# A change to a kernel

A Trainium2 kernel in raw Bass. Each change is traced through the code before it is run; then its result is given, and at the end why.

## The inputs

From the reference program:

~~~python
kernel_name = 'mk_adj_ffn_d1_adj_256_2352ec'
_drawn_inputs = setup_inputs
def setup_inputs(seed: int = 0):
    np.random.seed(seed)
    _w = jnp.asarray
    def _rec_inputs():
        import jax
        import jax.numpy as jnp
        _gk = jax.random.key(seed)
        x = -0.0005207 + 1.001 * jax.random.normal(jax.random.fold_in(_gk, 1), (64, 256, 256), jnp.float32)
        _a = jax.random.bernoulli(jax.random.fold_in(_gk, 2), 0.015625, (256, 256))
        adj = _a.astype(jnp.int32)
        return x, adj
    x, adj = _rec_inputs()
    def _L0_gnn_setup():
        import jax, jax.numpy as jnp
        import numpy as np
        B, N, IN_F = (8, 1024, 256)
        N_H, D_F = (4, 64)
        NEG_SLOPE = 0.2
        key = jax.random.key(seed)
        k1, k2, k3, k4 = jax.random.split(key, 4)
        h = jax.random.normal(k1, (B, N, IN_F), dtype=jnp.float32)
        adj = jax.random.randint(k2, (N, N), 0, 2, dtype=jnp.int32)
        W = jax.random.normal(k3, (IN_F, N_H * D_F), dtype=jnp.float32) * IN_F ** (-0.5)
        a = jax.random.normal(k4, (N_H, 2 * D_F), dtype=jnp.float32) * D_F ** (-0.5)
        return {'h': h, 'adj': adj, 'W': W, 'a': a}
    _L0_gnn_all = _L0_gnn_setup()
    _L0_gnn_in = {k: v for k, v in _L0_gnn_all.items() if k in ('W', 'a', )}
    del _L0_gnn_all
    def _L0_ffn_setup():
        import jax, jax.numpy as jnp
        import numpy as np
        C = 256
        EPS = 1e-05
        N_ITERS = 30
        def _layernorm(x, w, bias):
            mu = jnp.mean(x, axis=-1, keepdims=True)
            var = jnp.mean(jnp.square(x - mu), axis=-1, keepdims=True)
            return (x - mu) * jax.lax.rsqrt(var + EPS) * w + bias
        key = jax.random.key(seed)
        kx, kw, kb, klw, klb = jax.random.split(key, 5)
        x = jax.random.normal(kx, (8, 2048, C), dtype=jnp.float32)
        bound = 1.0 / np.sqrt(C)
        W = jax.random.uniform(kw, (C, C), minval=-bound, maxval=bound, dtype=jnp.float32)
        b = jax.random.uniform(kb, (C,), minval=-bound, maxval=bound, dtype=jnp.float32)
        ln_w = jnp.ones((C,), dtype=jnp.float32)
        ln_b = jnp.zeros((C,), dtype=jnp.float32)
        return {'x': x, 'ln_w': ln_w, 'ln_b': ln_b, 'W': W, 'b': b}
    _L0_ffn_all = _L0_ffn_setup()
    _L0_ffn_in = {k: v for k, v in _L0_ffn_all.items() if k in ('ln_w', 'ln_b', 'W', 'b', )}
    del _L0_ffn_all
    return {
        "x": x,
        "adj": adj,
        "L0_gnn_W": _L0_gnn_in["W"],
        "L0_gnn_a": _L0_gnn_in["a"],
        "L0_ffn_ln_w": _L0_ffn_in["ln_w"],
        "L0_ffn_ln_b": _L0_ffn_in["ln_b"],
        "L0_ffn_W": _L0_ffn_in["W"],
        "L0_ffn_b": _L0_ffn_in["b"],
    }
def setup_inputs(seed=0):
    import zlib
    import numpy as np
    out = dict(_drawn_inputs(seed))
    spreads = {'L0_ffn_ln_w': (1.0, 0.2), 'L0_ffn_ln_b': (0.0, 0.1)}
    factors = {}
    for name, (base, spread) in spreads.items():
        noise = np.random.default_rng([zlib.crc32(name.encode()), seed]).standard_normal(out[name].shape)
        drawn = base * np.exp(spread * noise) if base else spread * noise
        out[name] = jnp.asarray(drawn.astype(out[name].dtype))
    for name, factor in factors.items():
        out[name] = (out[name] * factor).astype(out[name].dtype)
    return out
~~~

## The kernel

This version passes the check below. Parts that the changes do not touch are left out, as marked.

~~~python
import concourse.bass as bass
import concourse.mybir as mybir
from contextlib import ExitStack
import numpy as np
F32 = mybir.dt.float32
F32R = mybir.dt.float32r
I32 = mybir.dt.int32
ALU = mybir.AluOpType
ACT = mybir.ActivationFunctionType
AX = mybir.AxisListType
P = 128
B, N, C = 64, 256, 256
HEADS, DH = 4, 64
NB = N // P
CB = C // P
EPS = 1e-5
SLOPE = 0.2
STEPS = 30
GAIN = 100.0
MASKED = -1e30
GBODY = 4
HBODY = NB * GBODY
HALVES = NB * B
SD = 2 * HEADS
# ... lines 25 to 41 stand in the diff
        slot(k, s - k * body, lambda l, s=s: 0 <= s - l < total)
    with eng.Fori(peeled, stop) as k:
        for j in range(body):
            slot(k, j, lambda l: True)
    for s in range(stop * body, total + high):
        slot(stop, s - stop * body, lambda l, s=s: 0 <= s - l < total)
def build(nc, x, adj, gnn_w, gnn_a, ln_w, ln_b, ffn_w, ffn_b, x1, out):
    ctx = ExitStack()
    with ctx:
        def sb(name, shape, dt=F32):
            return ctx.enter_context(nc.sbuf_tensor(name, shape, dt))
        def sem(name):
            return ctx.enter_context(nc.semaphore(name))
        ident = sb("ident", [P, P])
        avg = sb("avg", [P, P])
        exponent = sb("exponent", [P, 8])
        eps_t = sb("eps_t", [P, 8])
        gain_t = sb("gain_t", [P, 8])
# ... lines 60 to 62 left out
        adj_i = sb("adj_i", [P, NB, N], I32)
        mask = sb("mask", [P, NB, N])
        edge = sb("edge", [P, NB, N])
        has_edge = sb("has_edge", [P, NB])
        head_rows = sb("head_rows", [16, HEADS])
        w_raw = sb("w_raw", [P, CB, C])
# ... lines 69 to 74 stand in the diff
        b_bc = sb("b_bc", [P, C])
        c_sum = sb("c_sum", [P, C])
        c_bc = sb("c_bc", [P, C])
        xin = sb("xin", [P, 2, NB, C])
        xres = sb("xres", [P, 2, NB, C])
        g_st = sb("g_st", [P, 2, NB, 6])
        g_mv = sb("g_mv", [P, 2, NB, 2])
        g_ve = sb("g_ve", [P, 2, NB])
# ... lines 83 to 113 stand in the diff
        ps_e = ps[:, 3:5, :]
        ps_o = ps[:, 5, :]
        ps_et = ps[:, 6:8, :]
        s_in = sem("weights_loaded")
        s_id = sem("ident_ready")
        s_set = sem("setup_dve")
# ... lines 120 to 123 left out
        s_xres = [sem(f"xres_loaded{r}") for r in range(2)]
# ... lines 125 to 148 left out
        s_rcp = sem("rcp_ready")
        s_rn = sem("rnorm_ready")
        s_att = sem("att_ready")
        s_neg = sem("neg_ready")
# ... lines 153 to 165 stand in the diff
        f_g = sem("silu_done")
# ... lines 167 to 172 stand in the diff
        def graph(t, k, j):
# ... lines 174 to 180 stand in the diff
            sp.dma_start(a_bc[:], gnn_a.rearrange("h (two d) -> h two d", two=2).unsqueeze(0)
                         .to_broadcast([P, HEADS, 2, DH])).then_inc(s_in, 16)
            sp.dma_start(adj_i[:], adj.rearrange("(i p) j -> p i j", p=P)).then_inc(s_in, 16)
            sp.dma_start(w_raw[:], ffn_w.rearrange("(k p) c -> p k c", p=P)).then_inc(s_in, 16)
            sp.dma_start(b_bc[:], ffn_b.unsqueeze(0).to_broadcast([P, C])).then_inc(s_in, 16)
            sp.dma_start(lnw[:], ln_w.rearrange("(k p) -> p k", p=P),
                         allow_slow_non_contiguous=True).then_inc(s_in, 16)
# ... lines 188 to 200 stand in the diff
                if live(1):
                    g, r = j - 1, (j - 1) % 2
# ... lines 203 to 221 stand in the diff
            nc.gpsimd.memset(head_rows[:], 0.0).then_inc(s_id, 1)
            pool.wait_ge(s_id, 2)
            nc.gpsimd.affine_select(out=ident[:], in_=ident[:], compare_op=ALU.not_equal, fill=1.0, base=0,
                                    pattern=[[-1, P]], channel_multiplier=1).then_inc(s_id, 1)
            for q in range(4):
                pool.wait_ge(s_id, 3 + q)
                nc.gpsimd.affine_select(out=head_rows[:], in_=head_rows[:], compare_op=ALU.not_equal,
                                        fill=1.0, base=-HEADS * q, pattern=[[-1, HEADS]],
                                        channel_multiplier=1).then_inc(s_id, 1)
            nc.gpsimd.memset(exponent[:], -0.5).then_inc(s_id, 1)
            nc.gpsimd.memset(eps_t[:], EPS).then_inc(s_id, 1)
            nc.gpsimd.memset(gain_t[:], GAIN).then_inc(s_id, 1)
# ... lines 234 to 241 stand in the diff
                                            ALU.add).then_inc(s_gve, 1)
# ... lines 243 to 250 stand in the diff
                    for h in range(HEADS):
# ... lines 252 to 280 stand in the diff
            pe.wait_ge(s_in, 7 * 16)
            for a in range(CB):
                for k in range(CB):
                    last = nc.tensor.transpose(ps[:, 0, k * C + a * P:k * C + (a + 1) * P],
                                               w_raw[:, a, k * P:(k + 1) * P], ident[:])
            last.then_inc(s_wt, 1)
            pe.wait_ge(s_set, 3)
# ... lines 288 to 290 left out
            for k in range(CB):
                last = nc.tensor.matmul(ps[:, 2, 0:C], lnb_wide[:, k], w_t[:, k], start=(k == 0),
                                        stop=(k == CB - 1))
            last.then_inc(s_cv, 1)
# ... lines 295 to 302 stand in the diff
                    for c in range(CB):
                        for i in range(NB):
# ... lines 305 to 312 stand in the diff
                    for i in range(NB):
                        for c in range(CB):
# ... lines 315 to 322 stand in the diff
                    for i in range(NB):
                        for side in range(2):
                            last = nc.tensor.transpose(ps_t[0:16, side * N + i * P:side * N + (i + 1) * P],
                                                       sd[:, i, 4 * side:4 * side + 4], ident[:])
                    last.then_inc(s_lrp, 1)
                if live(1):
                    s, r = j - 1, (j - 1) % 2
                    pe.wait_ge(s_exp, k * HBODY + s + 1)
                    freed(pe, s_et, k * HBODY + s)
                    for h in range(HEADS):
                        for jb in range(NB):
                            col = (h % 2) * N + jb * P
# ... lines 335 to 337 left out
                if live(2):
                    s = j - 2
                    r, i, g4 = s % 2, s % NB, (s // NB) % GBODY
                    pe.wait_ge(s_et, k * HBODY + s + 1)
# ... lines 342 to 348 left out
                if live(-1):
# ... lines 350 to 352 left out
                    pe.wait_ge(s_rh, k * GBODY + g + 1)
                    freed(pe, s_ttr, k * HBODY + s)
                    for h in range(HEADS):
                        last = nc.tensor.matmul(ps_e[:, h // 2, (h % 2) * N:(h % 2 + 1) * N],
# ... lines 357 to 407 stand in the diff
                    freed(act, s_lrp, k * GBODY + g)
# ... lines 409 to 416 stand in the diff
                    freed(act, s_rh, k * GBODY + g - 1)
                    nc.scalar.activation(lr[:, r], ps_t[0:16].rearrange("p (a n) -> p a n", a=2),
                                         ACT.Copy).then_inc(s_lr, 1)
                if live(1):
                    s, r = j - 1, (j - 1) % 2
                    act.wait_ge(s_te, k * HBODY + s + 1)
                    freed(act, s_o, k * HBODY + s - 1)
                    nc.scalar.activation(ets[:, r].rearrange("p (a h) i n -> p a (h i n)", a=2), ps_et[:],
                                         ACT.Copy).then_inc(s_et, 1)
                if live(0):
                    s, r = j, j % 2
                    act.wait_ge(s_l, k * HBODY + s + 1)
                    act.wait_ge(s_nmx, k * HBODY + s + 1)
                    freed(act, s_rcp, k * HBODY + s - 3)
                    for h in range(HEADS):
# ... lines 432 to 469 stand in the diff
            done = [0]
            def step(ins):
                done[0] += 1
                ins.then_inc(s_set, 1)
                return done[0]
            dve.wait_ge(s_wt, 1)
            step(V.tensor_copy(w_t[:], ps[:, 0].rearrange("p (k c) -> p k c", k=CB)))
            dve.wait_ge(s_set, 1)
            for k in range(CB):
                last = V.tensor_scalar(w_s[:, k], w_t[:, k], lnw[:, k:k + 1], GAIN, ALU.mult, ALU.mult)
            step(last)
            dve.wait_ge(s_id, 11)
            for k in range(CB):
                last = V.tensor_scalar(lnb_wide[:, k], avg[:], 0.0, lnb[:, k:k + 1], ALU.mult, ALU.add)
            step(last)
# ... lines 485 to 491 stand in the diff
            step(V.tensor_scalar(c_bc[:], c_sum[:], GAIN, None, ALU.mult))
            for k in range(CB):
                for side in range(2):
                    n = step(V.tensor_tensor(prod[:], gw[:, k, 0:C].rearrange("p (h d) -> p h d", h=HEADS),
                                             a_bc[:, :, side], ALU.mult))
                    dve.wait_ge(s_set, n)
                    n = step(V.tensor_reduce(gw[:, k, C + HEADS * side:C + HEADS * (side + 1)], prod[:], AX.X,
                                             ALU.add))
                    dve.wait_ge(s_set, n)
            step(V.tensor_scalar(mask[:], adj_i[:], 0.0, MASKED, ALU.is_equal, ALU.mult))
            n = step(V.tensor_scalar(edge[:], adj_i[:], 0.0, None, ALU.not_equal))
            dve.wait_ge(s_set, n)
# ... lines 504 to 506 left out
            def slot(k, j, live):
                first = isinstance(k, int) and k == 0
                g0, h0 = k * GBODY, k * HBODY
                if live(0):
                    s, r = j, j % 2
                    dve.wait_ge(s_e, h0 + s + 1)
                    freed(dve, s_te, h0 + s - 1)
                    freed(dve, s_mxl, h0 + s - 1)
                    dve.sem_inc(passed["dve"], 1)
                    for h in range(HEADS):
                        last = V.tensor_tensor_reduce(out=em[:, r, h],
                                                      in0=ps_e[:, h // 2, (h % 2) * N:(h % 2 + 1) * N],
                                                      in1=mask[:, s % NB], scale=1.0, scalar=-3e38,
                                                      op0=ALU.add, op1=ALU.max, accum_out=mx[:, r, h:h + 1])
                    last.then_inc(s_ttr, 1)
                if live(3):
                    s = j - 3
# ... lines 524 to 530 stand in the diff
                                    ALU.mult).then_inc(s_att, 1)
                if live(0):
                    s, r = j, j % 2
                    dve.wait_ge(s_ttr, h0 + s + 1)
                    V.scalar_tensor_tensor(mxl[:, r], mx[:, r], SLOPE, mx[:, r], ALU.mult,
                                           ALU.max).then_inc(s_mxl, 1)
                    V.scalar_tensor_tensor(em[:, r].rearrange("p h n -> p (h n)"),
                                           em[:, r].rearrange("p h n -> p (h n)"), SLOPE,
                                           em[:, r].rearrange("p h n -> p (h n)"), ALU.mult,
                                           ALU.max).then_inc(s_l, 1)
# ... lines 541 to 562 stand in the diff
                    for i in range(NB):
                        last = V.bn_stats(g_st[:, r, i], xin[:, r, i])
                    last.then_inc(s_gbn, 1)
                    dve.wait_ge(s_gbn, g0 + g + 1)
                    dve.sem_inc(passed["dve"], 1)
# ... lines 568 to 575 stand in the diff
                    for i in range(NB):
# ... lines 577 to 584 stand in the diff
                                    sd[:, :, 0:8:6], ALU.subtract).then_inc(s_sdl, 1)
                if live(1):
                    s = j - 1
                    dve.wait_ge(s_exp, h0 + s + 1)
                    freed(dve, s_rn, h0 + s - 1)
                    V.reciprocal(rcp[:, s % 2], rs[:, s % 4]).then_inc(s_rcp, 1)
                    dve.wait_ge(s_rcp, h0 + s + 1)
                    freed(dve, s_att, h0 + s - 3)
                    V.tensor_scalar(rnorm[:, s % 4], rcp[:, s % 2], has_edge[:, s % NB:s % NB + 1], None,
                                    ALU.mult).then_inc(s_rn, 1)
                if live(7) and j % 2 == 1:
# ... lines 596 to 652 stand in the diff
    nc = bacc.Bacc("TRN2", target_bir_lowering=False, num_devices=1)
    names = ["x", "adj", "L0_gnn_W", "L0_gnn_a", "L0_ffn_ln_w", "L0_ffn_ln_b", "L0_ffn_W", "L0_ffn_b"]
    arrays, args = {}, []
# ... lines 656 to 661 left out
    x1 = nc.dram_tensor("x1_scratch", (ROWS, C), F32, kind="Internal").ap()
# ... lines 663 to 666 left out
~~~

## The check

Each version is built for the chip and then run in the instruction-level simulator with its race detector on. The run must end, and the outputs must be finite and agree with the reference within bounds. A version can fail by a data race, a semaphore race, a deadlock, NaN or inf, wrong values, a read of memory that it has not written, or a refusal by the build. The simulator fills memory that was never written with NaN and refuses most reads of bytes that still belong to an earlier tile.

## Change 1, to the kernel above

~~~diff
--- before.py
+++ after.py
@@ -25,17 +25,17 @@
 UT = 4
 UNITS = 8
 UF = UT * C
+HT = UT // 2
 ROWS = B * N
 BATCHES = ROWS // (P * UT * UNITS)
-SLOTS = STEPS * UNITS
-NORMS = SLOTS + UNITS
-SETUP_STEPS = 3 + 3 + 4 * CB + 4
+SLOTS = BATCHES * STEPS * UNITS
+SETUP_STEPS = 3 + 5 + 4 * CB + 4
 def freed(eng, sem, count):
     if not (isinstance(count, int) and count <= 0):
         eng.wait_ge(sem, count)
 def scan_slots(eng, total, body, lags, slot, peeled=1):
     low, high = min(lags), max(lags)
-    assert high <= body
+    assert high <= peeled * body
     stop = (total + low) // body if low < 0 else total // body
     for s in range(low, peeled * body):
         k = max(s, 0) // body
@@ -69,6 +69,8 @@
         w_t = sb("w_t", [P, CB, C])
         w_s = sb("w_s", [P, CB, C])
         w_c = sb("w_c", [P, CB, C])
+        w_hi = sb("w_hi", [P, CB, C], F32R)
+        w_lo = sb("w_lo", [P, CB, C], F32R)
         lnw = sb("lnw", [P, CB])
         lnb = sb("lnb", [P, CB])
         lnb_wide = sb("lnb_wide", [P, CB, P])
@@ -83,31 +85,40 @@
         g_rstd = sb("g_rstd", [P, 2, NB])
         hn = sb("hn", [P, 2, NB, C])
         hnt = sb("hnt", [P, 2, CB, N])
-        wh = sb("wh", [P, GBODY, NB, C])
         sd = sb("sd", [P, NB, 8, 4])
         lr = sb("lr", [16, 2, 2, N], F32R)
         rh = sb("rh", [16, 2, HEADS, N], F32R)
-        em = sb("em", [P, 2, HEADS, N])
         mx = sb("mx", [P, 2, HEADS])
         mxl = sb("mxl", [P, 2, HEADS])
         nmx = sb("nmx", [P, 2, HEADS])
         rs = sb("rs", [P, 4, HEADS])
         rcp = sb("rcp", [P, 2, HEADS])
         rnorm = sb("rnorm", [P, 4, HEADS])
-        ets = sb("ets", [P, 2, HEADS, NB, P])
-        att = sb("att", [P, GBODY, NB, C])
         neg = sb("neg", [P, 2, NB, C])
-        x1_sb = sb("x1_sb", [P, UNITS, UF])
+        x_st = sb("x_st", [P, 2, NB, 6])
+        x_mv2 = sb("x_mv2", [P, 2, NB, 2])
+        x_ve = sb("x_ve", [P, 2, NB])
+        x_rs = sb("x_rs", [P, 2, NB])
+        x_mv = sb("x_mv", [P, HALVES, 2])
+        x_rstd = sb("x_rstd", [P, HALVES])
+        x1_sb = sb("x1_sb", [P, 2, UNITS, UF])
         st = sb("st", [P, UNITS, UT, 6])
         mv = sb("mv", [P, UNITS, UT, 2])
         ve = sb("ve", [P, UNITS, UT])
         rstd = sb("rstd", [P, UNITS, UT])
-        rstd_g = sb("rstd_g", [P, UNITS, UT])
         state = sb("state", [P, UNITS, UF])
+        flat = state[:, :, :].rearrange("p u f -> p (u f)")
+        Q = UNITS * UF // 4
+        wh = flat[:, 0:Q].rearrange("p (g i c) -> p g i c", g=GBODY, i=NB)
+        em = flat[:, Q:2 * Q].rearrange("p (r h n) -> p r h n", r=2, h=HEADS)
+        ets = flat[:, 2 * Q:3 * Q].rearrange("p (r h i n) -> p r h i n", r=2, h=HEADS, i=NB)
+        att = flat[:, 3 * Q:4 * Q].rearrange("p (g i c) -> p g i c", g=GBODY, i=NB)
         TR = 4
         th = sb("th", [P, TR, UF])
         GR = 4
-        gts = sb("gts", [P, GR, CB, UT * P])
+        g_f = sb("g_f", [P, GR, CB, HT * P])
+        g_hi = sb("g_hi", [P, GR, CB, HT * P], F32R)
+        g_lo = sb("g_lo", [P, GR, CB, HT * P], F32R)
         ps = ctx.enter_context(nc.psum_tensor("ps", [P, 8, 512], F32))
         ps_t = ps[:, 0, :]
         ps_wh = ps[:, 1:3, 0:C + SD]
@@ -153,13 +164,19 @@
         s_ex = sem("elu_exp")
         s_el = sem("elu_sum")
         s_x1 = sem("x1_ready")
-        f_ld = [sem(f"f_loaded{u}") for u in range(UNITS)]
+        s_xbn = sem("x1_bn")
+        s_xmv = sem("x1_meanvar")
+        s_xve = sem("x1_ve")
+        s_xmc = sem("x1_mean_copied")
+        s_xrs = sem("x1_rstd")
+        s_xrg = sem("x1_rstd_gain")
+        f_ld = [[sem(f"f_loaded{p}_{u}") for u in range(UNITS)] for p in range(2)]
         f_st = [sem(f"f_stored{u}") for u in range(UNITS)]
         f_bn = sem("f_bn")
         f_mv = sem("f_meanvar")
         f_ve = sem("f_ve")
         f_rs = sem("f_rstd")
-        f_rg = sem("f_rstd_gain")
+        f_lo = sem("g_lo_ready")
         f_z = sem("state_ready")
         f_t = sem("tanh_done")
         f_u = sem("sum_done")
@@ -167,6 +184,7 @@
         f_tp = sem("g_transposed")
         f_tc = sem("gt_copied")
         f_mm = sem("product_done")
+        f_end = sem("last_state")
         f_out = sem("out_ready")
         passed = {e: sem(f"passed_{e}") for e in ("sp", "dve")}
         block = ctx.enter_context(nc.Block())
@@ -174,7 +192,9 @@
             g = k * GBODY + j
             return t.rearrange("(g i p) c -> g p i c", i=NB, p=P)[g]
         def unit(t, b, u):
-            return t.rearrange("(b u p t) c -> b u p (t c)", u=UNITS, p=P, t=UT)[b, u]
+            return t.rearrange("(b u t p) c -> b u p t c", u=UNITS, p=P, t=UT)[b, u]
+        def tiles(t, buf, u):
+            return t[:, buf, u].rearrange("p (t c) -> p t c", t=UT)
         @block.sync
         def _(sp):
             sp.dma_start(gw[:, :, 0:C], gnn_w.rearrange("(k p) c -> p k c", p=P)).then_inc(s_in, 16)
@@ -188,13 +208,15 @@
             sp.dma_start(lnb[:], ln_b.rearrange("(k p) -> p k", p=P),
                          allow_slow_non_contiguous=True).then_inc(s_in, 16)
             def slot(k, j, live):
-                if live(-6):
-                    g, r = j + 6, j % 2
+                if live(-7):
+                    g, r = j + 7, (j + 7) % 2
                     freed(sp, s_hn, k * GBODY + g - 1)
                     sp.sem_inc(passed["sp"], 1)
                     sp.dma_start(xin[:, r], graph(x, k, g)).then_inc(s_xin[r], 16)
                 if live(0):
                     g, r = j, j % 2
+                    freed(sp, s_xmv, k * GBODY + g - 1)
+                    sp.sem_inc(passed["sp"], 1)
                     freed(sp, s_x1st[r], 16 * (2 * k + g // 2))
                     sp.sem_inc(passed["sp"], 1)
                     sp.dma_start(xres[:, r], graph(x, k, g)).then_inc(s_xres[r], 16)
@@ -203,19 +225,21 @@
                     sp.wait_ge(s_x1, k * GBODY + g + 1)
                     sp.sem_inc(passed["sp"], 1)
                     sp.dma_start(graph(x1, k, g), xres[:, r]).then_inc(s_x1st[r], 16)
-            scan_slots(sp, B, GBODY, (-6, 0, 1), slot, peeled=2)
+            scan_slots(sp, B, GBODY, (-7, 0, 1), slot, peeled=2)
             for r in range(2):
                 sp.wait_ge(s_x1st[r], 16 * (B // 2))
-            with sp.Fori(0, BATCHES) as b:
-                for u in range(UNITS):
-                    sp.dma_start(x1_sb[:, u], unit(x1, b, u)).then_inc(f_ld[u], 16)
-                for u in range(UNITS):
-                    sp.wait_ge(f_out, b * UNITS + u + 1)
-                    sp.sem_inc(passed["sp"], 1)
-                    sp.dma_start(unit(out, b, u), x1_sb[:, u]).then_inc(f_st[u], 16)
-                for u in range(UNITS):
-                    sp.wait_ge(f_st[u], b * 16 + 16)
-                    sp.sem_inc(passed["sp"], 1)
+            for b in range(BATCHES + 1):
+                if b < BATCHES:
+                    for u in range(UNITS):
+                        if b >= 2:
+                            sp.wait_ge(f_st[u], 16 * (b - 1))
+                        sp.dma_start(tiles(x1_sb, b % 2, u), unit(x1, b, u)).then_inc(f_ld[b % 2][u], 16)
+                if b >= 1:
+                    for u in range(UNITS):
+                        sp.wait_ge(f_out, (b - 1) * UNITS + u + 1)
+                        sp.dma_start(unit(out, b - 1, u), tiles(x1_sb, (b - 1) % 2, u)).then_inc(f_st[u], 16)
+            for u in range(UNITS):
+                sp.wait_ge(f_st[u], 16 * BATCHES)
         @block.gpsimd
         def _(pool):
             nc.gpsimd.memset(ident[:], 0.0).then_inc(s_id, 1)
@@ -234,8 +258,8 @@
             nc.gpsimd.memset(avg[:], 1.0 / C).then_inc(s_id, 1)
             pool.wait_ge(s_id, 11)
             def slot(k, j, live):
-                if live(-6) and j % 2 == 0:
-                    g = (j + 6) // 2
+                if live(-7) and j % 2 == 1:
+                    g = (j + 7) // 2
                     r = g % 2
                     pool.wait_ge(s_gmv, k * GBODY + g + 1)
                     nc.gpsimd.tensor_tensor(g_ve[:, r], g_mv[:, r, :, 1], eps_t[:, 0:NB],
@@ -243,8 +267,26 @@
                     pool.wait_ge(s_gve, k * GBODY + g + 1)
                     nc.gpsimd.tensor_tensor(g_rstd[:, r], g_ve[:, r], exponent[:, 0:NB],
                                             ALU.pow).then_inc(s_grs, 1)
-                if live(-1) and j % 2 == 1:
-                    g = (j + 1) // 2
+                if live(6) and j % 2 == 0:
+                    g = (j - 6) // 2
+                    r = g % 2
+                    pool.wait_ge(s_neg, k * GBODY + g + 1)
+                    pool.wait_ge(s_xres[r], 16 * (2 * k + g // 2 + 1))
+                    nc.gpsimd.tensor_tensor(xres[:, r], xres[:, r], neg[:, r], ALU.add).then_inc(s_el, 1)
+                if live(8) and j % 2 == 0:
+                    g = (j - 8) // 2
+                    r = g % 2
+                    pool.wait_ge(s_xmv, k * GBODY + g + 1)
+                    nc.gpsimd.tensor_tensor(x_ve[:, r], x_mv2[:, r, :, 1], eps_t[:, 0:NB],
+                                            ALU.add).then_inc(s_xve, 1)
+                    pool.wait_ge(s_xve, k * GBODY + g + 1)
+                    nc.gpsimd.tensor_tensor(x_rs[:, r], x_ve[:, r], exponent[:, 0:NB],
+                                            ALU.pow).then_inc(s_xrs, 1)
+                    pool.wait_ge(s_xrs, k * GBODY + g + 1)
+                    nc.gpsimd.tensor_tensor(x_rstd[:, bass.ds(k * HBODY + 2 * g, NB)], x_rs[:, r],
+                                            gain_t[:, 0:NB], ALU.mult).then_inc(s_xrg, 1)
+                if live(-2) and j % 2 == 0:
+                    g = (j + 2) // 2
                     r = g % 2
                     pool.wait_ge(s_lr, k * GBODY + g + 1)
                     freed(pool, s_e, k * HBODY + 2 * g - 2)
@@ -252,29 +294,20 @@
                         last = nc.gpsimd.tensor_tensor(rh[:, r, h], lr[:, r, 1].bitcast(F32),
                                                        head_rows[:, h:h + 1].to_broadcast([16, N]), ALU.mult)
                     last.then_inc(s_rh, 1)
-            scan_slots(pool, HALVES, HBODY, (-6, -1), slot, peeled=2)
-            with pool.Fori(0, BATCHES) as b:
-                n0 = b * NORMS
-                s0 = b * SLOTS
-                def power(n, u):
+            scan_slots(pool, HALVES, HBODY, (-7, -2, 6, 8), slot, peeled=2)
+            def slot(k, j, live):
+                if live(0):
+                    u = j % UNITS
+                    pool.wait_ge(f_t, k * UNITS + j + 1)
+                    nc.gpsimd.tensor_tensor(state[:, u], state[:, u], th[:, j % TR], ALU.add).then_inc(f_u, 1)
+                if live(2):
+                    n, u = k * UNITS + j - 2, (j - 2) % UNITS
                     pool.wait_ge(f_mv, n + 1)
                     nc.gpsimd.tensor_tensor(ve[:, u], mv[:, u, :, 1], eps_t[:, 0:UT], ALU.add).then_inc(f_ve, 1)
                     pool.wait_ge(f_ve, n + 1)
                     nc.gpsimd.tensor_tensor(rstd[:, u], ve[:, u], exponent[:, 0:UT],
                                             ALU.pow).then_inc(f_rs, 1)
-                for u in range(UNITS):
-                    power(n0 + u, u)
-                    pool.wait_ge(f_rs, n0 + u + 1)
-                    nc.gpsimd.tensor_tensor(rstd_g[:, u], rstd[:, u], gain_t[:, 0:UT], ALU.mult).then_inc(f_rg, 1)
-                def slot(k, j, live):
-                    if live(0):
-                        u = j % UNITS
-                        pool.wait_ge(f_t, s0 + k * UNITS + j + 1)
-                        nc.gpsimd.tensor_tensor(state[:, u], state[:, u], th[:, j % TR],
-                                                ALU.add).then_inc(f_u, 1)
-                    if live(2):
-                        power(n0 + UNITS + k * UNITS + j - 2, (j - 2) % UNITS)
-                scan_slots(pool, SLOTS, UNITS, (0, 2), slot)
+            scan_slots(pool, SLOTS, UNITS, (0, 2), slot)
         @block.tensor
         def _(pe):
             pe.wait_ge(s_id, 11)
@@ -295,8 +328,8 @@
             pe.wait_ge(s_set, SETUP_STEPS)
             def slot(k, j, live):
                 first = isinstance(k, int) and k == 0
-                if live(-4) and j % 2 == 0:
-                    g = (j + 4) // 2
+                if live(-5) and j % 2 == 1:
+                    g = (j + 5) // 2
                     r = g % 2
                     pe.wait_ge(s_hn, k * GBODY + g + 1)
                     freed(pe, s_lr, k * GBODY + g - 1)
@@ -305,8 +338,8 @@
                             last = nc.tensor.transpose(ps_t[:, c * N + i * P:c * N + (i + 1) * P],
                                                        hn[:, r, i, c * P:(c + 1) * P], ident[:])
                     last.then_inc(s_hnp, 1)
-                if live(-3) and j % 2 == 1:
-                    g = (j + 3) // 2
+                if live(-4) and j % 2 == 0:
+                    g = (j + 4) // 2
                     r = g % 2
                     pe.wait_ge(s_hnt, k * GBODY + g + 1)
                     freed(pe, s_sdl, k * GBODY + g)
@@ -315,8 +348,8 @@
                             last = nc.tensor.matmul(ps_wh[:, i], hnt[:, r, c, i * P:(i + 1) * P], gw[:, c],
                                                     start=(c == 0), stop=(c == CB - 1))
                     last.then_inc(s_wh, 1)
-                if live(-1) and j % 2 == 1:
-                    g = (j + 1) // 2
+                if live(-2) and j % 2 == 0:
+                    g = (j + 2) // 2
                     pe.wait_ge(s_sdl, k * GBODY + g + 1)
                     if not (isinstance(k, int) and k * GBODY + g + 2 > B):
                         pe.wait_ge(s_hnt, k * GBODY + g + 2)
@@ -357,51 +390,50 @@
                                                 lr[:, r, 0, i * P:(i + 1) * P], rh[:, r, h],
                                                 start=True, stop=True)
                     last.then_inc(s_e, 1)
-            scan_slots(pe, HALVES, HBODY, (-4, -3, -2, -1, 1, 2), slot, peeled=2)
-            with pe.Fori(0, BATCHES) as b:
-                s0 = b * SLOTS
-                n0 = b * NORMS
-                def slot(k, j, live):
-                    first = isinstance(k, int) and k == 0
-                    m0 = s0 + k * UNITS
-                    if live(1):
-                        m = j - 1
-                        q = (m % 2) * 2
-                        pe.wait_ge(f_g, m0 + m + 1)
-                        if not (first and m < 2):
-                            pe.wait_ge(f_tc, m0 + m - 1)
+            scan_slots(pe, HALVES, HBODY, (-5, -4, -2, -1, 1, 2), slot, peeled=2)
+            def slot(k, j, live):
+                m0 = k * UNITS
+                if live(1):
+                    m = j - 1
+                    q = (m % 2) * 2
+                    pe.wait_ge(f_g, m0 + m + 1)
+                    freed(pe, f_lo, m0 + m - 1)
+                    for c in range(CB):
+                        for t in range(UT):
+                            last = nc.tensor.transpose(ps[:, q + c, t * P:(t + 1) * P],
+                                                       state[:, m % UNITS, t * C + c * P:t * C + (c + 1) * P],
+                                                       ident[:])
+                    last.then_inc(f_tp, 1)
+                if live(3):
+                    m = j - 3
+                    q, r = 4 + (m % 2) * 2, m % GR
+                    pe.wait_ge(f_tc, m0 + m + 1)
+                    freed(pe, f_z, m0 + UNITS + m - 1 if not (isinstance(k, int) and m0 + m < 2) else 0)
+                    for t in range(HT):
                         for c in range(CB):
-                            for t in range(UT):
-                                last = nc.tensor.transpose(ps[:, q + c, t * P:(t + 1) * P],
-                                                           state[:, m % UNITS, t * C + c * P:t * C + (c + 1) * P],
-                                                           ident[:])
-                        last.then_inc(f_tp, 1)
-                    if live(3):
-                        m = j - 3
-                        q = 4 + (m % 2) * 2
-                        pe.wait_ge(f_tc, m0 + m + 1)
-                        if not (first and m < 2):
-                            pe.wait_ge(f_z, n0 + k * UNITS + UNITS + m - 1)
-                        for t in range(UT):
-                            for c in range(CB):
-                                last = nc.tensor.matmul(ps[:, q + t // 2, (t % 2) * C:(t % 2 + 1) * C],
-                                                        gts[:, m % GR, c, t * P:(t + 1) * P], w_c[:, c],
-                                                        start=(c == 0), stop=(c == CB - 1))
-                        last.then_inc(f_mm, 1)
-                scan_slots(pe, SLOTS, UNITS, (1, 3), slot)
+                            nc.tensor.matmul(ps[:, q + 1, t * C:(t + 1) * C], g_f[:, r, c, t * P:(t + 1) * P],
+                                             w_c[:, c], start=(c == 0), stop=(c == CB - 1))
+                    pe.wait_ge(f_lo, m0 + m + 1)
+                    for t in range(HT):
+                        parts = [(g, w, c) for c in range(CB) for g, w in ((g_hi, w_hi), (g_hi, w_lo), (g_lo, w_hi))]
+                        for n, (g, w, c) in enumerate(parts):
+                            last = nc.tensor.matmul(ps[:, q, t * C:(t + 1) * C], g[:, r, c, t * P:(t + 1) * P],
+                                                    w[:, c], start=(n == 0), stop=(n == len(parts) - 1))
+                    last.then_inc(f_mm, 1)
+            scan_slots(pe, SLOTS, UNITS, (1, 3), slot)
         @block.scalar
         def _(act):
             def slot(k, j, live):
                 first = isinstance(k, int) and k == 0
-                if live(-4) and j % 2 == 0:
-                    g = (j + 4) // 2
+                if live(-5) and j % 2 == 1:
+                    g = (j + 5) // 2
                     r = g % 2
                     act.wait_ge(s_hnp, k * GBODY + g + 1)
                     freed(act, s_wh, k * GBODY + g - 1)
                     nc.scalar.activation(hnt[:, r], ps_t.rearrange("p (c n) -> p c n", c=CB),
                                          ACT.Copy).then_inc(s_hnt, 1)
-                if live(-2) and j % 2 == 0:
-                    g = (j + 2) // 2
+                if live(-3) and j % 2 == 1:
+                    g = (j + 3) // 2
                     act.wait_ge(s_wh, k * GBODY + g + 1)
                     freed(act, s_o, k * HBODY + 2 * (g - GBODY) + 2)
                     nc.scalar.activation(wh[:, g % GBODY], ps_wh[:, :, 0:C], ACT.Copy).then_inc(s_whc, 1)
@@ -409,8 +441,8 @@
                     nc.scalar.activation(sd[:, :, 0:8:6].bitcast(F32R),
                                          ps_wh[:, :, C:C + SD].rearrange("p i (a h) -> p i a h", a=2),
                                          ACT.Copy).then_inc(s_sdh, 1)
-                if live(-1) and j % 2 == 1:
-                    g = (j + 1) // 2
+                if live(-2) and j % 2 == 0:
+                    g = (j + 2) // 2
                     r = g % 2
                     act.wait_ge(s_lrp, k * GBODY + g + 1)
                     freed(act, s_e, k * HBODY + 2 * g - 2)
@@ -432,38 +464,34 @@
                         last = nc.scalar.activation(em[:, r, h], em[:, r, h], ACT.Exp, bias=nmx[:, r, h:h + 1],
                                                     accum_out=rs[:, s % 4, h:h + 1])
                     last.then_inc(s_exp, 1)
-                if live(6) and j % 2 == 0:
-                    g = (j - 6) // 2
-                    r = g % 2
-                    act.wait_ge(s_neg, k * GBODY + g + 1)
-                    nc.scalar.activation(neg[:, r], neg[:, r], ACT.Exp).then_inc(s_ex, 1)
-            scan_slots(act, HALVES, HBODY, (-4, -2, -1, 0, 1, 6), slot, peeled=2)
-            with act.Fori(0, BATCHES) as b:
-                s0 = b * SLOTS
-                n0 = b * NORMS
-                def slot(k, j, live):
-                    first = isinstance(k, int) and k == 0
-                    m0 = s0 + k * UNITS
-                    if live(2):
-                        m = j - 2
-                        q = (m % 2) * 2
-                        act.wait_ge(f_tp, m0 + m + 1)
-                        if not (first and m < GR):
-                            act.wait_ge(f_mm, m0 + m - GR + 1)
-                        nc.scalar.activation(gts[:, m % GR], ps[:, q:q + 2], ACT.Copy).then_inc(f_tc, 1)
-                    if live(1):
-                        m = j - 1
-                        act.wait_ge(f_u, m0 + m + 1)
-                        nc.scalar.activation(state[:, m % UNITS], state[:, m % UNITS], ACT.Silu,
-                                             scale=1.0 / GAIN).then_inc(f_g, 1)
-                    if live(0):
-                        m = j
-                        act.wait_ge(f_z, n0 + k * UNITS + m + 1)
-                        if not (first and m < TR):
-                            act.wait_ge(f_u, m0 + m - TR + 1)
-                        nc.scalar.activation(th[:, m % TR], state[:, m % UNITS], ACT.Tanh,
-                                             scale=1.0 / GAIN).then_inc(f_t, 1)
-                scan_slots(act, SLOTS, UNITS, (0, 1, 2), slot)
+                if live(5) and j % 2 == 1:
+                    g = (j - 5) // 2
+                    r = g % 2
+                    act.wait_ge(s_att, k * HBODY + 2 * g + 2)
+                    freed(act, s_x1, k * GBODY + g - 1)
+                    nc.scalar.activation(neg[:, r], att[:, g % GBODY], ACT.Exp).then_inc(s_ex, 1)
+            scan_slots(act, HALVES, HBODY, (-5, -3, -2, 0, 1, 5), slot, peeled=2)
+            def slot(k, j, live):
+                m0 = k * UNITS
+                if live(2):
+                    m = j - 2
+                    q, r = (m % 2) * 2, m % GR
+                    act.wait_ge(f_tp, m0 + m + 1)
+                    freed(act, f_mm, m0 + m - GR + 1)
+                    nc.scalar.activation(g_hi[:, r], ps[:, q:q + 2, 0:HT * P], ACT.Copy)
+                    nc.scalar.activation(g_f[:, r], ps[:, q:q + 2, HT * P:UT * P], ACT.Copy).then_inc(f_tc, 1)
+                if live(1):
+                    m = j - 1
+                    act.wait_ge(f_u, m0 + m + 1)
+                    nc.scalar.activation(state[:, m % UNITS], state[:, m % UNITS], ACT.Silu,
+                                         scale=1.0 / GAIN).then_inc(f_g, 1)
+                if live(0):
+                    m = j
+                    act.wait_ge(f_z, m0 + m + 1)
+                    freed(act, f_u, m0 + m - TR + 1)
+                    nc.scalar.activation(th[:, m % TR], state[:, m % UNITS], ACT.Tanh,
+                                         scale=1.0 / GAIN).then_inc(f_t, 1)
+            scan_slots(act, SLOTS, UNITS, (0, 1, 2), slot)
         @block.vector
         def _(dve):
             V = nc.vector
@@ -485,7 +513,11 @@
             dve.wait_ge(s_cm, 1)
             for k in range(CB):
                 last = V.tensor_tensor(w_c[:, k], w_s[:, k], ps[:, 1, 0:C], ALU.subtract)
-            step(last)
+            n = step(last)
+            dve.wait_ge(s_set, n)
+            n = step(V.tensor_copy(w_hi[:], w_c[:]))
+            dve.wait_ge(s_set, n)
+            step(V.tensor_tensor(w_lo[:], w_c[:], w_hi[:].bitcast(F32), ALU.subtract))
             dve.wait_ge(s_cv, 1)
             n = step(V.tensor_tensor(c_sum[:], ps[:, 2, 0:C], b_bc[:], ALU.add))
             dve.wait_ge(s_set, n)
@@ -524,7 +556,7 @@
                     i, g4 = s % NB, (s // NB) % GBODY
                     dve.wait_ge(s_o, h0 + s + 1)
                     dve.wait_ge(s_rn, h0 + s + 1)
-                    freed(dve, s_el, g0 + s // NB - GBODY + 1)
+                    freed(dve, s_x1, g0 + s // NB - GBODY + 1)
                     V.tensor_tensor(att[:, g4, i].rearrange("p (h d) -> p h d", h=HEADS),
                                     ps_o[:, i * C:(i + 1) * C].rearrange("p (h d) -> p h d", h=HEADS),
                                     rnorm[:, s % 4].unsqueeze(2).to_broadcast([P, HEADS, DH]),
@@ -541,22 +573,13 @@
                     dve.wait_ge(s_mxl, h0 + s + 1)
                     freed(dve, s_exp, h0 + s - 1)
                     V.tensor_scalar(nmx[:, r], mxl[:, r], -1.0, None, ALU.mult).then_inc(s_nmx, 1)
-                if live(7) and j % 2 == 1:
-                    g = (j - 7) // 2
+                if live(6) and j % 2 == 0:
+                    g = (j - 6) // 2
                     r = g % 2
                     dve.wait_ge(s_ex, g0 + g + 1)
-                    V.scalar_tensor_tensor(neg[:, r].rearrange("p i c -> p (i c)"),
-                                           att[:, g % GBODY].rearrange("p i c -> p (i c)"), 0.0,
-                                           neg[:, r].rearrange("p i c -> p (i c)"), ALU.max,
-                                           ALU.add).then_inc(s_el, 1)
-                if live(4) and j % 2 == 0:
-                    g = (j - 4) // 2
-                    r = g % 2
-                    dve.wait_ge(s_att, h0 + 2 * g + 2)
-                    freed(dve, s_x1, g0 + g - 1)
-                    V.tensor_scalar(neg[:, r], att[:, g % GBODY], 0.0, None, ALU.min).then_inc(s_neg, 1)
-                if live(-6) and j % 2 == 0:
-                    g = (j + 6) // 2
+                    V.tensor_scalar(neg[:, r], neg[:, r], 1.0, -1.0, ALU.min, ALU.add).then_inc(s_neg, 1)
+                if live(-7) and j % 2 == 1:
+                    g = (j + 7) // 2
                     r = g % 2
                     dve.wait_ge(s_xin[r], 16 * (2 * k + g // 2 + 1))
                     freed(dve, s_hn, g0 + g - 1)
@@ -568,8 +591,8 @@
                     for i in range(NB):
                         last = V.bn_aggr(g_mv[:, r, i], g_st[:, r, i])
                     last.then_inc(s_gmv, 1)
-                if live(-5) and j % 2 == 1:
-                    g = (j + 5) // 2
+                if live(-6) and j % 2 == 0:
+                    g = (j + 6) // 2
                     r = g % 2
                     dve.wait_ge(s_grs, g0 + g + 1)
                     freed(dve, s_hnp, g0 + g - 1)
@@ -577,8 +600,8 @@
                         last = V.tensor_scalar(hn[:, r, i], xin[:, r, i], g_mv[:, r, i, 0:1],
                                                g_rstd[:, r, i:i + 1], ALU.subtract, ALU.mult)
                     last.then_inc(s_hn, 1)
-                if live(-2) and j % 2 == 0:
-                    g = (j + 2) // 2
+                if live(-3) and j % 2 == 1:
+                    g = (j + 3) // 2
                     dve.wait_ge(s_sdh, g0 + g + 1)
                     V.tensor_tensor(sd[:, :, 1:8:6].bitcast(F32R),
                                     ps_wh[:, :, C:C + SD].rearrange("p i (a h) -> p i a h", a=2),
@@ -596,57 +619,101 @@
                     g = (j - 7) // 2
                     r = g % 2
                     dve.wait_ge(s_el, g0 + g + 1)
-                    dve.wait_ge(s_xres[r], 16 * (2 * k + g // 2 + 1))
                     V.scalar_tensor_tensor(xres[:, r].rearrange("p i c -> p (i c)"),
-                                           neg[:, r].rearrange("p i c -> p (i c)"), -1.0,
-                                           xres[:, r].rearrange("p i c -> p (i c)"), ALU.add,
+                                           att[:, g % GBODY].rearrange("p i c -> p (i c)"), 0.0,
+                                           xres[:, r].rearrange("p i c -> p (i c)"), ALU.max,
                                            ALU.add).then_inc(s_x1, 1)
-            scan_slots(dve, HALVES, HBODY, (-6, -5, -2, 0, 1, 3, 4, 7), slot, peeled=2)
-            with dve.Fori(0, BATCHES) as b:
-                n0 = b * NORMS
-                s0 = b * SLOTS
-                def stats(n, u, src):
-                    for t in range(UT):
-                        last = V.bn_stats(st[:, u, t], src[:, u, t * C:(t + 1) * C])
-                    last.then_inc(f_bn, 1)
-                    dve.wait_ge(f_bn, n + 1)
+                if live(8) and j % 2 == 0:
+                    g = (j - 8) // 2
+                    r = g % 2
+                    dve.wait_ge(s_x1, g0 + g + 1)
+                    freed(dve, s_xmv, g0 + g - 1)
+                    for i in range(NB):
+                        last = V.bn_stats(x_st[:, r, i], xres[:, r, i])
+                    last.then_inc(s_xbn, 1)
+                    dve.wait_ge(s_xbn, g0 + g + 1)
+                    freed(dve, s_xve, g0 + g - 1)
+                    freed(dve, s_xmc, g0 + g - 1)
                     dve.sem_inc(passed["dve"], 1)
-                    for t in range(UT):
-                        last = V.bn_aggr(mv[:, u, t], st[:, u, t])
-                    last.then_inc(f_mv, 1)
-                def normalise(u):
-                    dve.wait_ge(f_rg, b * UNITS + u + 1)
-                    for t in range(UT):
-                        last = V.tensor_scalar(state[:, u, t * C:(t + 1) * C], x1_sb[:, u, t * C:(t + 1) * C],
-                                               mv[:, u, t, 0:1], rstd_g[:, u, t:t + 1], ALU.subtract, ALU.mult)
-                    last.then_inc(f_z, 1)
-                for u in range(UNITS):
-                    dve.wait_ge(f_ld[u], b * 16 + 16)
-                    stats(n0 + u, u, x1_sb)
-                    if u >= 1:
-                        normalise(u - 1)
-                normalise(UNITS - 1)
-                def slot(k, j, live):
-                    m0 = s0 + k * UNITS
-                    if live(4):
-                        m = j - 4
-                        u, q = m % UNITS, 4 + (m % 2) * 2
-                        dve.wait_ge(f_mm, m0 + m + 1)
-                        dve.wait_ge(f_rs, n0 + k * UNITS + UNITS + m + 1)
-                        for t in range(UT):
-                            last = V.scalar_tensor_tensor(state[:, u, t * C:(t + 1) * C],
-                                                          ps[:, q + t // 2, (t % 2) * C:(t % 2 + 1) * C],
-                                                          rstd[:, u, t:t + 1], c_bc[:], ALU.mult, ALU.add)
-                        last.then_inc(f_z, 1)
-                    if live(1):
-                        m = j - 1
-                        dve.wait_ge(f_g, m0 + m + 1)
-                        stats(n0 + UNITS + k * UNITS + m, m % UNITS, state)
-                scan_slots(dve, SLOTS, UNITS, (1, 4), slot)
-                for u in range(UNITS):
-                    dve.wait_ge(f_z, n0 + SLOTS + u + 1)
-                    V.scalar_tensor_tensor(x1_sb[:, u], state[:, u], 1.0 / GAIN, x1_sb[:, u], ALU.mult,
-                                           ALU.add).then_inc(f_out, 1)
+                    for i in range(NB):
+                        last = V.bn_aggr(x_mv2[:, r, i], x_st[:, r, i])
+                    last.then_inc(s_xmv, 1)
+                    dve.wait_ge(s_xmv, g0 + g + 1)
+                    V.tensor_copy(x_mv[:, bass.ds(k * HBODY + 2 * g, NB)], x_mv2[:, r]).then_inc(s_xmc, 1)
+            scan_slots(dve, HALVES, HBODY, (-7, -6, -3, 0, 1, 3, 6, 7, 8), slot, peeled=2)
+            def normalise(b, u):
+                dve.wait_ge(f_ld[b % 2][u], 16 * (b // 2 + 1))
+                for t in range(UT):
+                    tile = (b * UNITS + u) * UT + t
+                    last = V.tensor_scalar(state[:, u, t * C:(t + 1) * C], x1_sb[:, b % 2, u, t * C:(t + 1) * C],
+                                           x_mv[:, tile, 0:1], x_rstd[:, tile:tile + 1], ALU.subtract, ALU.mult)
+                last.then_inc(f_z, 1)
+            def rest(m0, m):
+                q, r = (m % 2) * 2, m % GR
+                dve.wait_ge(f_tc, m0 + m + 1)
+                freed(dve, f_mm, m0 + m - GR + 1)
+                V.tensor_tensor(g_lo[:, r], ps[:, q:q + 2, 0:HT * P], g_hi[:, r].bitcast(F32),
+                                ALU.subtract).then_inc(f_lo, 1)
+            def stats(m0, m):
+                u = m % UNITS
+                dve.wait_ge(f_g, m0 + m + 1)
+                for t in range(UT):
+                    last = V.bn_stats(st[:, u, t], state[:, u, t * C:(t + 1) * C])
+                last.then_inc(f_bn, 1)
+                dve.wait_ge(f_bn, m0 + m + 1)
+                dve.sem_inc(passed["dve"], 1)
+                for t in range(UT):
+                    last = V.bn_aggr(mv[:, u, t], st[:, u, t])
+                last.then_inc(f_mv, 1)
+            def next_state(m0, m):
+                u, q = m % UNITS, 4 + (m % 2) * 2
+                dve.wait_ge(f_mm, m0 + m + 1)
+                dve.wait_ge(f_rs, m0 + m + 1)
+                for t in range(UT):
+                    bank, col = divmod((t + HT) % UT, HT)
+                    last = V.scalar_tensor_tensor(state[:, u, ((t + HT) % UT) * C:((t + HT) % UT + 1) * C],
+                                                  ps[:, q + bank, col * C:(col + 1) * C],
+                                                  rstd[:, u, (t + HT) % UT:(t + HT) % UT + 1], c_bc[:],
+                                                  ALU.mult, ALU.add)
+                return last
+            dve.wait_ge(s_xrg, B)
+            dve.wait_ge(s_xmc, B)
+            for u in range(UNITS):
+                normalise(0, u)
+            stats(0, 0)
+            rest(0, 0)
+            stats(0, 1)
+            rest(0, 1)
+            stats(0, 2)
+            for b in range(BATCHES):
+                def step_of_all(k, last_step):
+                    for u in range(UNITS):
+                        z = next_state(k * UNITS, u)
+                        if not last_step:
+                            z.then_inc(f_z, 1)
+                        else:
+                            if b + 1 < BATCHES:
+                                z.then_inc(f_end, 1)
+                                dve.wait_ge(f_end, b * UNITS + u + 1)
+                            else:
+                                z.then_inc(f_z, 1)
+                                dve.wait_ge(f_z, SLOTS + u + 1)
+                            V.scalar_tensor_tensor(x1_sb[:, b % 2, u], state[:, u], 1.0 / GAIN,
+                                                   x1_sb[:, b % 2, u], ALU.mult, ALU.add).then_inc(f_out, 1)
+                            if b + 1 < BATCHES:
+                                dve.wait_ge(f_out, b * UNITS + u + 1)
+                                normalise(b + 1, u)
+                        if not (isinstance(k, int) and k * UNITS + u + 2 >= SLOTS):
+                            rest(k * UNITS, u + 2)
+                        if not (isinstance(k, int) and k * UNITS + u + 3 >= SLOTS):
+                            stats(k * UNITS, u + 3)
+                first = b * STEPS
+                if b == 0:
+                    step_of_all(0, False)
+                    first = 1
+                with dve.Fori(first, (b + 1) * STEPS - 1) as k:
+                    step_of_all(k, False)
+                step_of_all((b + 1) * STEPS - 1, True)
 def kernel(**inputs):
     import concourse.bacc as bacc
     from concourse.bass_utils import run_bass_kernel_spmd
~~~

### Trace

1. The diff in order.
   - Constants: `HT = 2`. `BATCHES = 16384/4096 = 4`, `SLOTS = 960`, `SETUP_STEPS` goes from 18 to 20. The `scan_slots` assertion is loosened.
   - SBUF: `w_hi`, `w_lo`, the x1 statistics buffers, two `x1_sb` buffers, and `g_f`/`g_hi`/`g_lo` for `gts`. `wh`, `em`, `ets`, `att` become quarters of `state`.
   - Semaphores: the `s_x*` family, `f_ld[p][u]`, `f_lo`, `f_end`; `f_rg` goes.
   - SP: `xin` at lag -7, an extra wait before `xres`, unrolled batches.
   - Pool: ELU add, x1 rstd, one scan over 960 slots.
   - PE and ACT: shifted graph lags; split product on banks 4 to 7.
   - DVE: hi/lo weights, new ELU, x1 statistics, `rest`, hand-ordered steps.

2. Space. `x1_sb` is 65536 bytes, `state` 32768, `th` 16384, the three g buffers 24576. The rest, with gw, a_bc and prod sized from their uses, comes to about 65300. The total is near 204550 bytes against about 208 KiB. The lines for gw, a_bc and prod are left out, but the margin is about 8 KiB. `Q = 8*1024/4 = 2048` floats, and each of wh (4·2·256), em (2·4·256), ets (2·4·2·128) and att fills exactly that.

3. Setup count. The additions are `step(V.tensor_copy(w_hi...))` and the `w_lo` subtract, so two more steps. Each reads its predecessor after `dve.wait_ge(s_set, n)`. PE waits for 20, which covers both. The subtract reads `w_hi` as F32.

4. Scan bounds. Half-body scans with low -7 have stop = 121//8 = 15. The loop covers slots 16 to 119, where s-8 ≥ 8 and s+7 ≤ 126, so every lag is live. SP has stop = 57//4 = 14, slots 8 to 55, and s+7 ≤ 62 < 64. At the peeled slot s=8, lag 8 gives k=1, j=0, g=-4, so the global group is 0 and the write is at `k*HBODY+2*g = 0`. The tail reaches s=135, k=15, j=15, excluded by j even; s=134 gives g=3, group 63, offset 126. All 128 tiles are filled.

5. Does the SP order deadlock? SP slot t loads xin(t+7) after hn(t+5) (DVE slot 2t+4), xres(t) after x1 statistics of t-2 (DVE 2t+4), then stores x1(t-1) (DVE 2t+5). xres(t) is first needed by Pool at 2t+6, and xin(t+7) by DVE at 2t+7. DVE up to 2t+5 needs only xin(t+6) or earlier, loaded in slot t-1. No cycle arises.

6. The shifted front pipeline for group g: xin statistics at 2g-7, hn 2g-6, transposes and hnt 2g-5, wh matmul 2g-4, copy and sd 2g-3, lr and rh 2g-2, scores from 2g-1. Bank 0 is shared: hnp(g) waits for lr(g-2), issued at 2g-6, and lrp(g-1) at 2g-4 waits `s_hnt` for hnt(g), at 2g-5. At Pool slot 2g-2, live(8) waits on DVE's statistics of group g-5 in that same slot, before rh(g). DVE slot 2g-2 needs scores of half 2g-2, made by PE at 2g-3 with rh(g-1). So rh(g) is not required there, and the loop stays open.

7. New ELU. ACT writes `neg = exp(att)`; DVE makes `min(neg,1)-1`; Pool adds it into `xres`; DVE adds `max(att,0)`. That equals x + ELU(att). ACT reuses `neg[r]` after `freed(act, s_x1, ...g - 1)`, so x1(g-2), hence Pool's read, is over. `att` of g-4 is released by `s_x1` ≥ g-3. `xres` reload waits for both the statistics and the store. Pool waits `s_xres[r]` at 16·(g//2+1).

8. Same-engine reuse on Pool: `x_rs[:, r]` is rewritten for g while the gain multiply of g-2 read it, with no wait on `s_xrg`. Is that open? Pool first waits `s_xve` for the add of g, issued after that multiply. The Trainium skill's GPSIMD page says each core takes its own 16 partitions in turn, and both instructions use the same partitions per core; the engine queue is FIFO. The add's completion follows the multiply's. `x_st` and `x_mv2` have explicit waits on `s_xmv`, `s_xmc`, `s_xve`.

9. Aliasing of `state`. First normalise writes follow `dve.wait_ge(s_xrg, B)` and `s_xmc` ≥ 64. The latter follows x1(63), hence s_el, s_neg, s_ex (ACT's att read), s_att, s_o (PE's ets and wh reads), and s_et/s_te (em reads). All four quarters are dead by then. `x_mv` is read after its own copies have completed.

10. Row layout. Group rows are (g i p) and unit rows (b u t p), so half 2g+i equals `tile = (b*UNITS+u)*UT+t`. They agree. SP loads x1 only after both `s_x1st` counts reach 512.

11. Counts of `f_z`. Eight normalises give 8; next_state(m) makes it m+9. On a last step with `b + 1 < BATCHES`, `f_end` takes the increment and the following normalise supplies the one for `f_z`; in the last batch `f_z` takes it directly, so the count still grows once per slot. The final wait `SLOTS+u+1` for m = 952+u is m+9. PE's wait m+7 is next_state(m-2), the reader of the same bank pair.

12. Deadlock in the second phase. DVE order is next_state(m), rest(m+2), stats(m+3). mm(m) needs rest(m) and next_state(m-2), both earlier. PE issues transpose(m+2) before mm(m); it needs silu(m+2) and rest(m), and DVE has passed stats(m+2) by then. rest(m+2) needs ACT's copy, which needs f_mm of m-2. Pool's rs(m) follows add(m+2), whose tanh needs next_state(m-6). Everything precedes. Prologue: rest 0 and 1, stats 0 to 2, then next_state(0). It fits. In the tail, rest and stats stop at 960.

13. Split product. ACT fills `g_hi` from tiles 0 and 1 and `g_f` from tiles 2 and 3; `f_tc` on the second covers the first by FIFO. `rest` reads those banks after f_tc, so no collision; transpose(m) waits f_lo ≥ m-1. Bank q holds tiles 0 and 1, each group of six closed before the next `start`, which clears bits but not data as the Trainium skill's PSUM page states. Bank q+1 holds tiles 2 and 3. next_state's `divmod` maps 2,3 to bank 1 and 0,1 to bank 0. The omitted lo·lo term is small. g buffers recycle after f_mm of m-4.

14. Batches. Batch 2 loads buffer 0 after `f_st[u]` ≥ 16, so after f_out of batch 0; its load wait is 32. Loads of b+1 are issued before stores of b wait, so normalise(b+1) is fed. Stores 2 and 3 may overlap on one semaphore, but only 64 is awaited. normalise over `state[u]` waits `f_out`, after the in-place output sum read it.

15. Forecast: no fault was found. The riskiest access is normalise into the memory formerly holding wh, em, ets and att, closed by `dve.wait_ge(s_xmc, B)`. Residual risk lies in register-indexed statistic writes and rounding over 30 steps.

Verdict before the run: it passes the check (chance of passing: 82 in 100).

### Result

The version passed the check.

## Why change 1 passed

A near version failed with a semaphore race:

~~~text
SemaphoreRace: DVE (I-4791) waits for semaphore $148 f_loaded0 >= 16, which can be met by SP (I-346) (incremented it to 16) and also by SP (I-354) (incremented it to 32): on hardware the wait may pass after either.
~~~

From that version to this one:

~~~diff
--- before.py
+++ after.py
@@ -171,5 +171,5 @@
         s_xrs = sem("x1_rstd")
         s_xrg = sem("x1_rstd_gain")
-        f_ld = [sem(f"f_loaded{u}") for u in range(UNITS)]
+        f_ld = [[sem(f"f_loaded{p}_{u}") for u in range(UNITS)] for p in range(2)]
         f_st = [sem(f"f_stored{u}") for u in range(UNITS)]
         f_bn = sem("f_bn")
@@ -234,5 +234,5 @@
                         if b >= 2:
                             sp.wait_ge(f_st[u], 16 * (b - 1))
-                        sp.dma_start(tiles(x1_sb, b % 2, u), unit(x1, b, u)).then_inc(f_ld[u], 16)
+                        sp.dma_start(tiles(x1_sb, b % 2, u), unit(x1, b, u)).then_inc(f_ld[b % 2][u], 16)
                 if b >= 1:
                     for u in range(UNITS):
@@ -643,5 +643,5 @@
             scan_slots(dve, HALVES, HBODY, (-7, -6, -3, 0, 1, 3, 6, 7, 8), slot, peeled=2)
             def normalise(b, u):
-                dve.wait_ge(f_ld[u], 16 * (b + 1))
+                dve.wait_ge(f_ld[b % 2][u], 16 * (b // 2 + 1))
                 for t in range(UT):
                     tile = (b * UNITS + u) * UT + t
@@ -693,6 +693,10 @@
                             z.then_inc(f_z, 1)
                         else:
-                            z.then_inc(f_end, 1)
-                            dve.wait_ge(f_end, b * UNITS + u + 1)
+                            if b + 1 < BATCHES:
+                                z.then_inc(f_end, 1)
+                                dve.wait_ge(f_end, b * UNITS + u + 1)
+                            else:
+                                z.then_inc(f_z, 1)
+                                dve.wait_ge(f_z, SLOTS + u + 1)
                             V.scalar_tensor_tensor(x1_sb[:, b % 2, u], state[:, u], 1.0 / GAIN,
                                                    x1_sb[:, b % 2, u], ALU.mult, ALU.add).then_inc(f_out, 1)
~~~

The easiest place to break is the prefetch of `x1_sb`. SP's program order issues loads of batches 0 and 1 with no wait between them (`if b >= 2:`), so for each unit two loads can be in flight. The near version gave both `f_ld[u]`, and DVE waited `f_ld[u], 16 * (b + 1)`. The message shows this for unit 0: `f_loaded0 >= 16` can be met by I-346 or by I-354. Eight loads apart, these are likely unit 0 of batch 0 and of batch 1.

In this version `f_ld[b % 2][u]` gives each parity its own semaphore, and the wait becomes `16 * (b // 2 + 1)`: 16, 16, 32, 32. The second load on one semaphore, batch b after b-2, sits behind `sp.wait_ge(f_st[u], 16 * (b - 1))`. That store was issued after `f_out`, which DVE raises after normalise's wait for batch b-2. So the earlier wait has passed before the later increment can occur.

The last hunk of the diff answers a second fault, which the message does not name. With `f_end` taking the increment in the last batch too, `f_z` would stop at 960, while PE waits for up to 966.

The rule comes from the message. The DMA skill page agrees: one semaphore per in-flight slot, since a wait can pass before the earlier transfer has landed. Harm from the near version on a chip is not run.

The trace in hindsight. The forecast was right. Step 14 came nearest: it recounted the wait of 32 and the path `f_st[u]` ≥ 16 back to f_out of batch 0. It used this for the bytes only and never asked whether batch 1's load could meet batch 0's wait. So the split of `f_ld` by parity, the line that answers the message, was not argued.



Step 2 rests partly on left-out shapes. The run settles step 15's doubts, in the simulator only, about register-indexed statistic writes and rounding over 30 steps.

To carry over. When a change prefetches the next batch into a second buffer, check for each wait on a load semaphore that every later load which the wait does not count is ordered after that wait, or after the completion increments of the loads it counts; separate buffers alone do not give that.
